# A change to a kernel

A Trainium2 kernel in raw Bass. Each change is traced through the code before it is run; then its result is given, and at the end why.

## The inputs

From the reference program:

~~~python
kernel_name = 'mk_rec_standalone_d1_rec_r8_7b5d07'
_drawn_inputs = setup_inputs
def setup_inputs(seed: int=0):
    np.random.seed(seed)
    _w = jnp.asarray
    def _rec_inputs():
        import jax
        import jax.numpy as jnp
        _rk = jax.random.key(seed)
        r_padded_embeddings = -0.000161372 + 0.999968 * jax.random.normal(jax.random.fold_in(_rk, 1), (512, 200, 128), jnp.float32)
        r_lengths = jax.random.randint(jax.random.fold_in(_rk, 2), (512,), 1, 200, jnp.int32)
        return (r_padded_embeddings, r_lengths)
    r_padded_embeddings, r_lengths = _rec_inputs()
    def _L0_rec_setup():
        import jax, jax.numpy as jnp
        import numpy as np
        LN_EPS = 1e-05
        key = jax.random.key(seed)
        k1, k2, k3 = jax.random.split(key, 3)
        B, L, D = (512, 200, 128)
        padded_embeddings = jax.random.normal(k1, (B, L, D), dtype=jnp.float32)
        lengths = jnp.maximum(jax.random.randint(k2, (B,), 0, L), 1).astype(jnp.int64)
        w_att = jax.random.normal(k3, (D,), dtype=jnp.float32) * (1.0 / np.sqrt(D))
        b_att = jnp.zeros((1,), dtype=jnp.float32)
        ln_gamma = jnp.ones((D,), dtype=jnp.float32)
        ln_beta = jnp.zeros((D,), dtype=jnp.float32)
        return {'padded_embeddings': padded_embeddings, 'lengths': lengths, 'w_att': w_att, 'b_att': b_att, 'ln_gamma': ln_gamma, 'ln_beta': ln_beta}
    _L0_rec_all = _L0_rec_setup()
    _L0_rec_in = {k: v for k, v in _L0_rec_all.items() if k in ('w_att', 'b_att', 'ln_gamma', 'ln_beta')}
    del _L0_rec_all
    return {'r_padded_embeddings': r_padded_embeddings, 'r_lengths': r_lengths, 'L0_rec_w_att': _L0_rec_in['w_att'], 'L0_rec_b_att': _L0_rec_in['b_att'], 'L0_rec_ln_gamma': _L0_rec_in['ln_gamma'], 'L0_rec_ln_beta': _L0_rec_in['ln_beta']}
def setup_inputs(seed=0):
    import zlib
    import numpy as np
    out = dict(_drawn_inputs(seed))
    spreads = {'L0_rec_ln_gamma': (1.0, 0.2), 'L0_rec_ln_beta': (0.0, 0.1)}
    factors = {}
    for name, (base, spread) in spreads.items():
        noise = np.random.default_rng([zlib.crc32(name.encode()), seed]).standard_normal(out[name].shape)
        drawn = base * np.exp(spread * noise) if base else spread * noise
        out[name] = jnp.asarray(drawn.astype(out[name].dtype))
    for name, factor in factors.items():
        out[name] = (out[name] * factor).astype(out[name].dtype)
    return out
~~~

## The kernel

This version passes the check below. Lines that stand in the diff are not repeated here, as marked.

~~~python
from contextlib import ExitStack
import concourse.bass as bass
from concourse import mybir
ALU = mybir.AluOpType
ACT = mybir.ActivationFunctionType
AX_X = mybir.AxisListType.X
F32 = mybir.dt.float32
I32 = mybir.dt.int32
P = 128
LN_EPS = 1e-5
MASKED = -3.0e38
def attention_pool_layernorm(nc, x, lengths, w_att, b_att, ln_gamma, ln_beta, out):
    B, L, D = x.shape
    SEGS = 8
    ROWS = L // SEGS
    TB = P // SEGS
    TILES = B // TB
    PB = 2 * TB
# ... lines 19 to 27 stand in the diff
    with ExitStack() as ctx:
        def sb(name, shape, dt=F32):
            return ctx.enter_context(nc.sbuf_tensor(name, shape, dt))
        def psum(name, shape):
            return ctx.enter_context(nc.psum_tensor(name, shape, F32))
        def sem(name):
            return ctx.enter_context(nc.semaphore(name))
        xs = [sb(f"x_slot{s}", [P, ROWS, D]) for s in range(SLOTS)]
        w_rep = sb("w_rep", [P, D])
        gamma_rep = sb("gamma_rep", [P, D])
        beta_rep = sb("beta_rep", [P, D])
        b_rep = sb("b_rep", [P, 1])
        ident = sb("ident", [P, P])
        sel = sb("sel", [P, 3 * TB])
        fold = sb("fold", [P, PB])
        len_i = sb("len_i", [TILES, TB], I32)
        len_f = sb("len_f", [TILES, TB])
        len_off = sb("len_off", [TILES, TB])
        len_end = sb("len_end", [TILES, TB])
        len_exp = sb("len_exp", [TILES, TB, SEGS])
        len_p = sb("len_p", [P, TILES])
# ... lines 49 to 74 stand in the diff
        len_ps = psum("len_ps", [P, 512])
# ... lines 76 to 93 stand in the diff
        seg_max_turned = sem("seg_max_turned")
        batch_max_ready = sem("batch_max_ready")
        neg_max_spread = sem("neg_max_spread")
        neg_max_turned = sem("neg_max_turned")
# ... lines 98 to 127 stand in the diff
                    load(g, s)
            for g in range(ROUNDS):
                sp.wait_ge(result_ready, g + 1)
                sp.dma_start(out_rounds[g], result[:, g, :]).then_inc(out_written, 16)
# ... lines 132 to 145 stand in the diff
            pool.iota(pos[:, :], pattern=[[1, ROWS]], base=0, channel_multiplier=ROWS,
# ... lines 147 to 402 stand in the diff
    import numpy as _np
    import concourse.bacc as _bacc
    from concourse import mybir as _mybir
    from concourse.bass_utils import run_bass_kernel_spmd as _run
    nc = _bacc.Bacc("TRN2", target_bir_lowering=False, num_devices=1)
    arrays, args = {}, []
    for name in _INS:
        a = _np.ascontiguousarray(inputs[name])
        arrays[f"in_{name}_dram"] = a
        args.append(nc.dram_tensor(f"in_{name}_dram", a.shape, _mybir.dt.from_np(a.dtype), kind="ExternalInput").ap())
    B, _, D = inputs['r_padded_embeddings'].shape
    args.append(nc.dram_tensor("out_dram", (B, D), _mybir.dt.float32, kind="ExternalOutput").ap())
    attention_pool_layernorm(nc, *args)
    r = _run(nc, [arrays], core_ids=[0])
    return r.results[0]["out_dram"]
~~~

## The check

Each version is built for the chip and then run in the instruction-level simulator with its race detector on. The run must end, and the outputs must be finite and agree with the reference within bounds. A version can fail by a data race, a semaphore race, a deadlock, NaN or inf, wrong values, a read of memory that it has not written, or a refusal by the build. The simulator fills memory that was never written with NaN and refuses most reads of bytes that still belong to an earlier tile. The race detector takes semaphore waits and drains, with what follows from them, as order. Queue order serves between TensorE's matmuls and transposes, except in the row-tile case below; on another engine it does not order a compute instruction's write after an earlier compute instruction's read, whatever the distance. It also counts as data races, when nothing orders them, two engines on one PSUM bank and 32-partition quadrant, reads included; two matmuls from different row tiles of one tiling mode into one bank and quadrant; and two Pool instructions in which different Q7 cores both read or both write the same 16 partitions, the cores being counted from each operand's start partition. A wait on an engine's compute instruction covers its earlier compute instructions. Most reads of SBUF or PSUM bytes last written under another tensor's name are refused, padding included.

## Change 1, to the kernel above

~~~diff
--- before.py
+++ after.py
@@ -19,9 +19,10 @@
     GROUPS = P // PB
     SLOTS = 2 * GROUPS
     ROUNDS = TILES // SLOTS
-    DVE_ROWS = 17
-    POOL_ROWS = ROWS - DVE_ROWS
-    assert L % SEGS == 0 and D == P and PB == 32 and TILES % SLOTS == 0
+    BUFS = 4
+    POOL_ROWS = 9
+    HALF = ROWS // 2
+    assert L % SEGS == 0 and D == P and PB == 32 and TILES % SLOTS == 0 and SLOTS % BUFS == 0
     x_tiles = x.rearrange("(t b) (s j) d -> t (b s) (j d)", b=TB, s=SEGS)
     out_rounds = out.rearrange("(g p) d -> g p d", p=P)
     len_tiles = lengths.rearrange("(t b) -> t b", b=TB)
@@ -49,26 +50,24 @@
         pos = sb("pos", [P, ROWS])
         is_pad = sb("is_pad", [P, TILES, ROWS])
         penalty = sb("penalty", [P, TILES, ROWS])
-        dve_prods = sb("dve_prods", [P, 2, DVE_ROWS, D])
-        prods = sb("prods", [P, 2, POOL_ROWS, D])
-        scores = sb("scores", [P, 2, 2, ROWS])
-        masked = sb("masked", [P, 2, 2, ROWS])
-        seg_max = sb("seg_max", [P, 2, 2])
-        batch_max = sb("batch_max", [2, 2, TB])
-        neg_max_exp = sb("neg_max_exp", [2, 2, TB, SEGS])
-        neg_max = sb("neg_max", [P, 2, 2])
-        probs = sb("probs", [P, 2, 2, ROWS])
-        seg_sum = sb("seg_sum", [P, 2, 2])
-        weights = sb("weights", [P, 2, 2, ROWS, PB])
+        dve_prods = sb("dve_prods", [P, 2, ROWS - POOL_ROWS, D])
+        pool_prods = sb("pool_prods", [P, 2, POOL_ROWS, D])
+        scores = sb("scores", [P, BUFS, ROWS])
+        masked = sb("masked", [P, BUFS, ROWS])
+        seg_max = sb("seg_max", [P, BUFS])
+        batch_max = sb("batch_max", [1, BUFS, TB])
+        neg_max_exp = sb("neg_max_exp", [1, BUFS, TB, SEGS])
+        neg_max = sb("neg_max", [P, BUFS])
+        probs = sb("probs", [P, BUFS, ROWS])
+        seg_sum = sb("seg_sum", [P, BUFS])
+        weights = sb("weights", [P, BUFS, ROWS, PB])
         partial = sb("partial", [P, 2, D])
-        inv_sum = sb("inv_sum", [P, 1])
-        pooled = sb("pooled", [P, ROUNDS, D])
+        raw = sb("raw", [P, ROUNDS, D])
         stats = sb("stats", [P, ROUNDS, 6])
         mean_var = sb("mean_var", [P, ROUNDS, 2])
-        var_eps = sb("var_eps", [P, ROUNDS])
+        eps_z2 = sb("eps_z2", [P, ROUNDS])
         std = sb("std", [P, ROUNDS])
         rstd = sb("rstd", [P, ROUNDS])
-        normed = sb("normed", [P, ROUNDS, D])
         scaled = sb("scaled", [P, ROUNDS, D])
         result = sb("result", [P, ROUNDS, D])
         w_ps = psum("w_ps", [P, 512])
@@ -76,18 +75,23 @@
         seg_max_ps = psum("seg_max_ps", [P, 512])
         neg_max_ps = psum("neg_max_ps", [P, 512])
         partial_ps = [psum(f"partial_ps{k}", [P, 512]) for k in range(2)]
-        pooled_ps = psum("pooled_ps", [P, 512])
-        consts_landed = sem("consts_landed")
-        x_landed = [sem(f"x_landed{s}") for s in range(SLOTS)]
-        tiles_summed = sem("tiles_summed")
-        sel_step = sem("sel_step")
+        raw_ps = psum("raw_ps", [P, 512])
+        z_ps = psum("z_ps", [P, 512])
+        w_landed = sem("w_landed")
+        len_landed = sem("len_landed")
+        b_landed = sem("b_landed")
+        gamma_landed = sem("gamma_landed")
+        beta_landed = sem("beta_landed")
+        select_step = sem("select_step")
         consts_made = sem("consts_made")
-        setup_dve = sem("setup_dve")
+        weights_zeroed = sem("weights_zeroed")
+        setup_step = sem("setup_step")
         len_exp_ready = sem("len_exp_ready")
         len_p_ready = sem("len_p_ready")
         w_ps_ready = sem("w_ps_ready")
+        x_landed = [sem(f"x_landed{s}") for s in range(SLOTS)]
+        dve_scores = sem("dve_scores")
         prods_ready = sem("prods_ready")
-        dve_scores = sem("dve_scores")
         act_scores = sem("act_scores")
         masked_ready = sem("masked_ready")
         seg_max_ready = sem("seg_max_ready")
@@ -98,30 +102,41 @@
         neg_max_ready = sem("neg_max_ready")
         probs_ready = sem("probs_ready")
         weights_ready = sem("weights_ready")
+        tiles_summed = sem("tiles_summed")
         partial_copied = sem("partial_copied")
-        pooled_summed = sem("pooled_summed")
-        pooled_read = sem("pooled_read")
-        inv_ready = sem("inv_ready")
-        pooled_ready = sem("pooled_ready")
+        raw_summed = sem("raw_summed")
+        z_summed = sem("z_summed")
+        raw_copied = sem("raw_copied")
         stats_ready = sem("stats_ready")
-        mean_ready = sem("mean_ready")
-        var_ready = sem("var_ready")
+        mean_var_ready = sem("mean_var_ready")
+        eps_z2_ready = sem("eps_z2_ready")
         std_ready = sem("std_ready")
         rstd_ready = sem("rstd_ready")
-        normed_ready = sem("normed_ready")
         scaled_ready = sem("scaled_ready")
         result_ready = sem("result_ready")
         out_written = sem("out_written")
         def row_vector(v):
             return v.rearrange("(o d) -> o d", o=1)
+        def each_step(step, eng):
+            for s in range(SLOTS):
+                step(0, s, lambda back, s=s: (s - back, s - back) if s >= back else None)
+            with eng.Fori(1, ROUNDS) as g:
+                for s in range(SLOTS):
+                    step(g, s, lambda back, g=g, s=s: (SLOTS * g + s - back, (s - back) % SLOTS))
+        LAST = TILES - 1
         block = ctx.enter_context(nc.Block())
         @block.sync
         def _(sp):
             def load(g, s):
                 sp.dma_start(xs[s][:, :, :].rearrange("p j d -> p (j d)"),
                              x_tiles[g * SLOTS + s]).then_inc(x_landed[s], 16)
+            sp.dma_start(w_rep[:, :], row_vector(w_att).broadcast_to([P, D])).then_inc(w_landed, 16)
+            sp.dma_start(len_i[:, :], len_tiles).then_inc(len_landed, 16)
+            sp.dma_start(b_rep[:, :], row_vector(b_att).broadcast_to([P, 1])).then_inc(b_landed, 16)
             for s in range(SLOTS):
                 load(0, s)
+            sp.dma_start(gamma_rep[:, :], row_vector(ln_gamma).broadcast_to([P, D])).then_inc(gamma_landed, 16)
+            sp.dma_start(beta_rep[:, :], row_vector(ln_beta).broadcast_to([P, D])).then_inc(beta_landed, 16)
             with sp.Fori(1, ROUNDS) as g:
                 for s in range(SLOTS):
                     sp.wait_ge(tiles_summed, (g - 1) * SLOTS + s + 1)
@@ -132,14 +147,14 @@
             sp.wait_ge(out_written, 16 * ROUNDS)
         @block.gpsimd
         def _(pool):
-            pool.memset(ident[:, :], 1.0).then_inc(sel_step, 1)
-            pool.memset(sel[:, :], 1.0).then_inc(sel_step, 1)
-            pool.wait_ge(sel_step, 2)
+            pool.memset(ident[:, :], 1.0).then_inc(select_step, 1)
+            pool.memset(sel[:, :], 1.0).then_inc(select_step, 1)
+            pool.wait_ge(select_step, 2)
             pool.affine_select(out=ident[:, :], in_=ident[:, :], compare_op=ALU.is_equal, fill=0.0, base=0,
                                pattern=[[-1, P]], channel_multiplier=1).then_inc(consts_made, 1)
             pool.affine_select(out=sel[:, :], in_=sel[:, :], compare_op=ALU.is_ge, fill=0.0, base=SEGS * TB,
-                               pattern=[[-SEGS, 3 * TB]], channel_multiplier=1).then_inc(sel_step, 1)
-            pool.wait_ge(sel_step, 3)
+                               pattern=[[-SEGS, 3 * TB]], channel_multiplier=1).then_inc(select_step, 1)
+            pool.wait_ge(select_step, 3)
             pool.affine_select(out=sel[:, :], in_=sel[:, :], compare_op=ALU.is_ge, fill=0.0,
                                base=SEGS - 1 - SEGS * TB,
                                pattern=[[SEGS, 3 * TB]], channel_multiplier=-1).then_inc(consts_made, 1)
@@ -147,256 +162,250 @@
                       allow_small_or_imprecise_dtypes=True).then_inc(consts_made, 1)
             pool.iota(len_off[:, :], pattern=[[L, TB]], base=0, channel_multiplier=0,
                       allow_small_or_imprecise_dtypes=True).then_inc(consts_made, 1)
-            pool.memset(weights[:, :, :, :, :].rearrange("p a b j c -> p (a b j c)"), 0.0).then_inc(consts_made, 1)
-            def multiply(g, i, k, first):
-                s = 2 * i + k
+            pool.memset(weights[:, :, :, :].rearrange("p b j c -> p (b j c)"), 0.0).then_inc(weights_zeroed, 1)
+            pool.wait_ge(consts_made, 4)
+            pool.wait_ge(weights_zeroed, 1)
+            pool.wait_ge(w_landed, 16)
+            def multiply(g, s, two_back):
                 pool.wait_ge(x_landed[s], 16 * (g + 1))
-                if s == 0 and first:
-                    pool.wait_ge(consts_landed, 80)
-                if s >= 2 or not first:
-                    pool.wait_ge(act_scores, SLOTS * g + s - 1)
-                pool.tensor_tensor(prods[:, k, :, :], xs[s][:, DVE_ROWS:ROWS, :],
+                if two_back:
+                    pool.wait_ge(act_scores, two_back[0] + 1)
+                pool.tensor_tensor(pool_prods[:, s % 2, :, :], xs[s][:, 0:POOL_ROWS, :],
                                    w_rep[:, :].unsqueeze(1).to_broadcast([P, POOL_ROWS, D]),
                                    ALU.mult).then_inc(prods_ready, 1)
-            def spread(n, par, first):
-                if first:
-                    pool.wait_ge(consts_made, 5)
-                pool.wait_ge(probs_ready, n + 1)
-                for k in range(2):
-                    pool.tensor_tensor(
-                        weights[:, par, k, :, k * TB:(k + 1) * TB],
-                        probs[:, par, k, :].unsqueeze(2).to_broadcast([P, ROWS, TB]),
-                        sel[:, TB:2 * TB].unsqueeze(1).to_broadcast([P, ROWS, TB]),
-                        ALU.mult).then_inc(weights_ready, 1)
-            def round_(g, first):
-                for i in range(GROUPS):
-                    multiply(g, i, 0, first)
-                    multiply(g, i, 1, first)
-                    if i > 0 or not first:
-                        n = GROUPS * g + i - 1
-                        if i >= 3 or not first:
-                            pool.wait_ge(tiles_summed, 2 * (n - 1))
-                        spread(n, (i - 1) % 2, first)
-            round_(0, True)
-            with pool.Fori(1, ROUNDS) as g:
-                round_(g, False)
-            pool.wait_ge(tiles_summed, 2 * (GROUPS * ROUNDS - 2))
-            spread(GROUPS * ROUNDS - 1, 1, False)
+            def spread(t, s, reused):
+                b, half = s % BUFS, s % 2
+                pool.wait_ge(probs_ready, t + 1)
+                if reused:
+                    pool.wait_ge(tiles_summed, t - BUFS + 1)
+                pool.tensor_tensor(
+                    weights[:, b, :, half * TB:(half + 1) * TB],
+                    probs[:, b, :].unsqueeze(2).to_broadcast([P, ROWS, TB]),
+                    sel[:, TB:2 * TB].unsqueeze(1).to_broadcast([P, ROWS, TB]),
+                    ALU.mult).then_inc(weights_ready, 1)
+            def step(g, s, back):
+                multiply(g, s, back(2))
+                if back(2):
+                    spread(*back(2), reused=back(2 + BUFS) is not None)
+            each_step(step, pool)
+            for t in (LAST - 1, LAST):
+                spread(t, t % SLOTS, True)
         @block.scalar
         def _(act):
-            act.dma_start(w_rep[:, :], row_vector(w_att).broadcast_to([P, D])).then_inc(consts_landed, 16)
-            act.dma_start(len_i[:, :], len_tiles).then_inc(consts_landed, 16)
-            act.dma_start(b_rep[:, :], row_vector(b_att).broadcast_to([P, 1])).then_inc(consts_landed, 16)
-            act.dma_start(gamma_rep[:, :], row_vector(ln_gamma).broadcast_to([P, D])).then_inc(consts_landed, 16)
-            act.dma_start(beta_rep[:, :], row_vector(ln_beta).broadcast_to([P, D])).then_inc(consts_landed, 16)
-            act.wait_ge(consts_landed, 80)
+            act.wait_ge(w_landed, 16)
             act.copy(w_ps[:, 0:D], w_rep[:, :]).then_inc(w_ps_ready, 1)
-            def sum_rows(g, i, k, first, lo, hi):
-                s = 2 * i + k
-                if lo == 0:
-                    act.wait_ge(prods_ready, SLOTS * g + s + 1)
-                    if k == 0 and (i >= 2 or not first):
-                        act.wait_ge(masked_ready, GROUPS * g + i - 1)
-                for r in range(lo, hi):
-                    done = act.activation(prods[:, k, r, :], prods[:, k, r, :], ACT.Copy,
-                                          accum_out=scores[:, i % 2, k, DVE_ROWS + r:DVE_ROWS + r + 1])
-                    if r == POOL_ROWS - 1:
+            def sum_rows(s, lo, hi):
+                for j in range(lo, hi):
+                    done = act.activation(pool_prods[:, s % 2, j, :], pool_prods[:, s % 2, j, :], ACT.Copy,
+                                          accum_out=scores[:, s % BUFS, j:j + 1])
+                    if j == POOL_ROWS - 1:
                         done.then_inc(act_scores, 1)
-            def spread_max(n, par):
-                act.wait_ge(batch_max_ready, n + 1)
-                act.activation(neg_max_exp[:, par, :, :],
-                               batch_max[:, par, :].unsqueeze(2).to_broadcast([2, TB, SEGS]),
+            def spread_max(t, s):
+                b = s % BUFS
+                act.wait_ge(batch_max_ready, t + 1)
+                act.activation(neg_max_exp[:, b, :, :], batch_max[:, b, :].unsqueeze(2).to_broadcast([1, TB, SEGS]),
                                ACT.Copy, scale=-1.0).then_inc(neg_max_spread, 1)
-            def exponentials(n, par):
-                act.wait_ge(neg_max_turned, n + 1)
-                act.copy(neg_max[:, par, :], neg_max_ps[:, 0:2]).then_inc(neg_max_ready, 1)
-                act.wait_ge(neg_max_ready, n + 1)
-                for k in range(2):
-                    done = act.activation(probs[:, par, k, :], masked[:, par, k, :], ACT.Exp,
-                                          bias=neg_max[:, par, k:k + 1], accum_out=seg_sum[:, par, k:k + 1])
-                done.then_inc(probs_ready, 1)
-            def copy_partial(n, par):
-                act.wait_ge(tiles_summed, 2 * n + 2)
+            def exponentials(t, s):
+                b = s % BUFS
+                act.wait_ge(neg_max_turned, t + 1)
+                act.copy(neg_max[:, b:b + 1], neg_max_ps[:, 0:1]).then_inc(neg_max_ready, 1)
+                act.wait_ge(neg_max_ready, t + 1)
+                act.activation(probs[:, b, :], masked[:, b, :], ACT.Exp, bias=neg_max[:, b:b + 1],
+                               accum_out=seg_sum[:, b:b + 1]).then_inc(probs_ready, 1)
+            def copy_partial(t, s):
+                par = (s // 2) % 2
+                act.wait_ge(tiles_summed, t + 2)
                 act.copy(partial[:, par, :], partial_ps[par][:, 0:D]).then_inc(partial_copied, 1)
-            half = POOL_ROWS // 2
-            def round_(g, first):
-                for i in range(GROUPS):
-                    n = GROUPS * g + i
-                    before = i > 0 or not first
-                    if i >= 2 or not first:
-                        copy_partial(n - 2, i % 2)
-                    sum_rows(g, i, 0, first, 0, POOL_ROWS)
-                    sum_rows(g, i, 1, first, 0, half)
-                    if before:
-                        spread_max(n - 1, (i - 1) % 2)
-                    sum_rows(g, i, 1, first, half, POOL_ROWS)
-                    if before:
-                        exponentials(n - 1, (i - 1) % 2)
-            round_(0, True)
-            with act.Fori(1, ROUNDS) as g:
-                round_(g, False)
-            last = GROUPS * ROUNDS - 1
-            copy_partial(last - 1, 0)
-            spread_max(last, 1)
-            exponentials(last, 1)
-            for g in range(ROUNDS):
-                if g == ROUNDS - 1:
-                    copy_partial(last, 1)
-                act.wait_ge(var_ready, g + 1)
-                act.activation(std[:, g:g + 1], var_eps[:, g:g + 1], ACT.Sqrt).then_inc(std_ready, 1)
+            def step(g, s, back):
+                act.wait_ge(prods_ready, SLOTS * g + s + 1)
+                if back(BUFS):
+                    act.wait_ge(masked_ready, back(BUFS)[0] + 1)
+                sum_rows(s, 0, 2)
+                if back(1):
+                    spread_max(*back(1))
+                sum_rows(s, 2, 5)
+                if back(1):
+                    exponentials(*back(1))
+                sum_rows(s, 5, POOL_ROWS)
+                if s % 2 == 0 and back(4):
+                    copy_partial(*back(4))
+                if s == 3 and back(SLOTS):
+                    square_z(g - 1)
+            def square_z(g):
+                act.wait_ge(z_summed, GROUPS * (g + 1))
+                act.activation(eps_z2[:, bass.ds(g, 1)], z_ps[:, 0:1], ACT.Square,
+                               scale=LN_EPS ** 0.5).then_inc(eps_z2_ready, 1)
+            each_step(step, act)
+            spread_max(LAST, LAST % SLOTS)
+            exponentials(LAST, LAST % SLOTS)
+            copy_partial(LAST - 3, (LAST - 3) % SLOTS)
+            def deviation(g):
+                act.wait_ge(eps_z2_ready, g + 1)
+                act.wait_ge(mean_var_ready, g + 1)
+                act.activation(std[:, g:g + 1], mean_var[:, g, 1:2], ACT.Sqrt,
+                               bias=eps_z2[:, g:g + 1]).then_inc(std_ready, 1)
+            for g in range(ROUNDS - 1):
+                deviation(g)
+            square_z(ROUNDS - 1)
+            copy_partial(LAST - 1, (LAST - 1) % SLOTS)
+            deviation(ROUNDS - 1)
         @block.tensor
         def _(pe):
-            pe.wait_ge(consts_made, 5)
+            pe.wait_ge(consts_made, 4)
             pe.wait_ge(len_exp_ready, 1)
             pe.matmul(len_ps[:, 0:TILES], len_exp[:, :, :].rearrange("t b s -> t (b s)"),
                       ident[0:TILES, 0:TILES], start=True, stop=True).then_inc(len_p_ready, 1)
-            def pair(g, i, first):
-                n = GROUPS * g + i
-                par = i % 2
-                pe.wait_ge(seg_max_ready, n + 1)
-                pe.matmul(seg_max_ps[0:2, 0:P], seg_max[:, par, :], ident[:, :],
+            def turn_max(t, s):
+                pe.wait_ge(seg_max_ready, t + 1)
+                pe.matmul(seg_max_ps[0:1, 0:P], seg_max[:, s % BUFS:s % BUFS + 1], ident[:, :],
                           start=True, stop=True).then_inc(seg_max_turned, 1)
-                pe.wait_ge(neg_max_spread, n + 1)
-                pe.matmul(neg_max_ps[:, 0:2], neg_max_exp[:, par, :, :].rearrange("t b s -> t (b s)"),
-                          ident[0:2, 0:2], start=True, stop=True).then_inc(neg_max_turned, 1)
-                for m in range(2 * ROWS):
-                    k, j = divmod(m, ROWS)
+            def turn_back(t, s):
+                pe.wait_ge(neg_max_spread, t + 1)
+                pe.matmul(neg_max_ps[:, 0:1], neg_max_exp[:, s % BUFS, :, :].rearrange("o b s -> o (b s)"),
+                          ident[0:1, 0:1], start=True, stop=True).then_inc(neg_max_turned, 1)
+            def weighted_sums(t, s, lo, hi):
+                if lo == 0:
+                    pe.wait_ge(weights_ready, t + 1)
+                for j in range(lo, hi):
+                    m = (s % 2) * ROWS + j
                     q = m % GROUPS
-                    if j == 0:
-                        pe.wait_ge(weights_ready, SLOTS * g + 2 * i + k + 1)
-                    done = pe.matmul(partial_ps[par][PB * q:PB * (q + 1), 0:D], weights[:, par, k, j, :],
-                                     xs[2 * i + k][:, j, :], start=(m < GROUPS), stop=(m >= 2 * ROWS - GROUPS))
+                    done = pe.matmul(partial_ps[(s // 2) % 2][PB * q:PB * (q + 1), 0:D], weights[:, s % BUFS, j, :],
+                                     xs[s][:, j, :], start=(m < GROUPS), stop=(m >= 2 * ROWS - GROUPS))
                     if j == ROWS - 1:
                         done.then_inc(tiles_summed, 1)
-                if i == 0 and not first:
-                    pe.wait_ge(pooled_read, g)
-                pe.wait_ge(partial_copied, n + 1)
-                rows = slice(PB * i, PB * (i + 1))
-                pe.matmul(pooled_ps[rows, 0:D], fold[:, :], partial[:, par, :], start=True, stop=True)
-                pe.matmul(pooled_ps[rows, D:D + 1], sel[:, TB:3 * TB], seg_sum[:, par, 0:1],
-                          start=True, stop=False)
-                pe.matmul(pooled_ps[rows, D:D + 1], sel[:, 0:2 * TB], seg_sum[:, par, 1:2],
-                          start=False, stop=True).then_inc(pooled_summed, 1)
-            for i in range(GROUPS):
-                pair(0, i, True)
-            with pe.Fori(1, ROUNDS) as g:
-                for i in range(GROUPS):
-                    pair(g, i, False)
+            def sum_z(s):
+                rows, b = slice(PB * (s // 2), PB * (s // 2 + 1)), s % BUFS
+                pe.matmul(z_ps[rows, 0:1], sel[:, TB:3 * TB], seg_sum[:, b:b + 1], start=True, stop=False)
+                pe.matmul(z_ps[rows, 0:1], sel[:, 0:2 * TB], seg_sum[:, b + 1:b + 2],
+                          start=False, stop=True).then_inc(z_summed, 1)
+            def fold_groups(pair, s):
+                rows, par = slice(PB * (s // 2), PB * (s // 2 + 1)), (s // 2) % 2
+                pe.wait_ge(partial_copied, pair + 1)
+                pe.matmul(raw_ps[rows, 0:D], fold[:, :], partial[:, par, :],
+                          start=True, stop=True).then_inc(raw_summed, 1)
+            def step(g, s, back):
+                if back(3):
+                    weighted_sums(*back(3), HALF, ROWS)
+                if back(1):
+                    turn_max(*back(1))
+                    turn_back(*back(1))
+                if back(2):
+                    weighted_sums(*back(2), 0, HALF)
+                if s % 2 == 0 and back(4):
+                    if s == 4 and back(SLOTS):
+                        pe.wait_ge(raw_copied, g)
+                        pe.wait_ge(eps_z2_ready, g)
+                    sum_z(back(4)[1])
+                    fold_groups(GROUPS * g + s // 2 - 2, back(4)[1])
+            each_step(step, pe)
+            weighted_sums(LAST - 2, (LAST - 2) % SLOTS, HALF, ROWS)
+            weighted_sums(LAST - 1, (LAST - 1) % SLOTS, 0, HALF)
+            turn_max(LAST, LAST % SLOTS)
+            weighted_sums(LAST - 1, (LAST - 1) % SLOTS, HALF, ROWS)
+            turn_back(LAST, LAST % SLOTS)
+            sum_z((LAST - 3) % SLOTS)
+            fold_groups(TILES // 2 - 2, (LAST - 3) % SLOTS)
+            weighted_sums(LAST, LAST % SLOTS, 0, ROWS)
+            sum_z((LAST - 1) % SLOTS)
+            fold_groups(TILES // 2 - 1, (LAST - 1) % SLOTS)
         @block.vector
         def _(dve):
-            dve.wait_ge(consts_landed, 80)
-            dve.wait_ge(consts_made, 5)
-            dve.tensor_copy(len_f[:, :], len_i[:, :]).then_inc(setup_dve, 1)
+            dve.wait_ge(len_landed, 16)
+            dve.wait_ge(consts_made, 4)
+            dve.tensor_copy(len_f[:, :], len_i[:, :]).then_inc(setup_step, 1)
             dve.tensor_reduce(fold[:, :], ident[:, :].rearrange("p (q c) -> p c q", q=GROUPS), AX_X,
-                              ALU.add).then_inc(setup_dve, 1)
-            dve.wait_ge(setup_dve, 2)
-            dve.tensor_tensor(len_end[:, :], len_f[:, :], len_off[:, :], ALU.add).then_inc(setup_dve, 1)
-            dve.wait_ge(setup_dve, 3)
+                              ALU.add).then_inc(setup_step, 1)
+            dve.wait_ge(setup_step, 2)
+            dve.tensor_tensor(len_end[:, :], len_f[:, :], len_off[:, :], ALU.add).then_inc(setup_step, 1)
+            dve.wait_ge(setup_step, 3)
             dve.tensor_copy(len_exp[:, :, :],
                             len_end[:, :].unsqueeze(2).to_broadcast([TILES, TB, SEGS])).then_inc(len_exp_ready, 1)
             dve.wait_ge(len_p_ready, 1)
-            dve.tensor_copy(len_p[:, :], len_ps[:, 0:TILES]).then_inc(setup_dve, 1)
-            dve.wait_ge(setup_dve, 4)
+            dve.tensor_copy(len_p[:, :], len_ps[:, 0:TILES]).then_inc(setup_step, 1)
+            dve.wait_ge(setup_step, 4)
             dve.tensor_tensor(is_pad[:, :, :], pos[:, :].unsqueeze(1).to_broadcast([P, TILES, ROWS]),
                               len_p[:, :].unsqueeze(2).to_broadcast([P, TILES, ROWS]),
-                              ALU.is_ge).then_inc(setup_dve, 1)
-            dve.wait_ge(setup_dve, 5)
+                              ALU.is_ge).then_inc(setup_step, 1)
+            dve.wait_ge(setup_step, 5)
+            dve.wait_ge(b_landed, 16)
             dve.tensor_scalar(penalty[:, :, :], is_pad[:, :, :], MASKED, b_rep[:, 0:1],
-                              ALU.mult, ALU.add).then_inc(setup_dve, 1)
-            dve.wait_ge(setup_dve, 6)
+                              ALU.mult, ALU.add).then_inc(setup_step, 1)
+            dve.wait_ge(setup_step, 6)
             dve.wait_ge(w_ps_ready, 1)
-            def score_rows(g, i, k, lo, hi, first):
-                if lo == 0:
-                    dve.wait_ge(x_landed[2 * i + k], 16 * (g + 1))
-                    if i > 0 or not first:
-                        dve.wait_ge(dve_scores, SLOTS * g + 2 * i + k - 1)
+            def score_rows(s, lo, hi):
                 for j in range(lo, hi):
-                    done = dve.tensor_tensor_reduce(dve_prods[:, k, j, :], xs[2 * i + k][:, j, :], w_ps[:, 0:D],
-                                                    1.0, 0.0, ALU.mult, ALU.add,
-                                                    scores[:, i % 2, k, j:j + 1])
-                    if j == DVE_ROWS - 1:
+                    done = dve.tensor_tensor_reduce(dve_prods[:, s % 2, j - POOL_ROWS, :], xs[s][:, j, :],
+                                                    w_ps[:, 0:D], 1.0, 0.0, ALU.mult, ALU.add,
+                                                    scores[:, s % BUFS, j:j + 1])
+                    if j == ROWS - 1:
                         done.then_inc(dve_scores, 1)
-            def mask(g, i, n, par):
-                dve.wait_ge(dve_scores, 2 * n + 2)
-                dve.wait_ge(act_scores, 2 * n + 2)
-                t = SLOTS * g + 2 * i
-                dve.tensor_tensor(masked[:, par, :, :], scores[:, par, :, :], penalty[:, bass.ds(t, 2), :],
+            def mask(t, s):
+                b = s % BUFS
+                dve.wait_ge(dve_scores, t + 1)
+                dve.wait_ge(act_scores, t + 1)
+                dve.tensor_tensor(masked[:, b:b + 1, :], scores[:, b:b + 1, :], penalty[:, bass.ds(t, 1), :],
                                   ALU.add).then_inc(masked_ready, 1)
-            def segment_max(n, par):
-                dve.wait_ge(masked_ready, n + 1)
-                dve.tensor_reduce(seg_max[:, par, :], masked[:, par, :, :], AX_X, ALU.max).then_inc(seg_max_ready, 1)
-            def across_segments(n, par):
-                dve.wait_ge(seg_max_turned, n + 1)
-                dve.tensor_reduce(batch_max[:, par, :],
-                                  seg_max_ps[0:2, 0:P].rearrange("t (b s) -> t b s", s=SEGS),
+            def segment_max(t, s):
+                b = s % BUFS
+                dve.wait_ge(masked_ready, t + 1)
+                dve.tensor_reduce(seg_max[:, b:b + 1], masked[:, b, :], AX_X, ALU.max).then_inc(seg_max_ready, 1)
+            def across_segments(t, s):
+                dve.wait_ge(seg_max_turned, t + 1)
+                dve.tensor_reduce(batch_max[:, s % BUFS, :],
+                                  seg_max_ps[0:1, 0:P].rearrange("o (b s) -> o b s", s=SEGS),
                                   AX_X, ALU.max).then_inc(batch_max_ready, 1)
-            def invert_sums(g):
-                dve.wait_ge(pooled_summed, GROUPS * (g + 1))
-                dve.reciprocal(inv_sum[:, :], pooled_ps[:, D:D + 1]).then_inc(inv_ready, 1)
-            def divide(g):
-                dve.wait_ge(inv_ready, g + 1)
-                dve.tensor_scalar(pooled[:, bass.ds(g, 1), :].rearrange("p o d -> p (o d)"),
-                                  pooled_ps[:, 0:D], inv_sum[:, 0:1], None,
-                                  ALU.mult).then_inc(pooled_read, 1)
+            def step(g, s, back):
+                dve.wait_ge(x_landed[s], 16 * (g + 1))
+                if back(2):
+                    dve.wait_ge(dve_scores, back(2)[0] + 1)
+                lo = POOL_ROWS
+                score_rows(s, lo, lo + 6)
+                if back(1):
+                    mask(*back(1))
+                score_rows(s, lo + 6, lo + 8)
+                if back(1):
+                    segment_max(*back(1))
+                score_rows(s, lo + 8, lo + 12)
+                if back(1):
+                    across_segments(*back(1))
+                score_rows(s, lo + 12, ROWS)
+                if s == 3 and back(SLOTS):
+                    dve.wait_ge(raw_summed, GROUPS * g)
+                    dve.bn_stats(stats[:, bass.ds(g - 1, 1), :].rearrange("p o d -> p (o d)"),
+                                 raw_ps[:, 0:D]).then_inc(stats_ready, 1)
+                    dve.tensor_copy(raw[:, bass.ds(g - 1, 1), :].rearrange("p o d -> p (o d)"),
+                                    raw_ps[:, 0:D]).then_inc(raw_copied, 1)
+            each_step(step, dve)
+            mask(LAST, LAST % SLOTS)
+            segment_max(LAST, LAST % SLOTS)
+            across_segments(LAST, LAST % SLOTS)
             def moments(g):
-                dve.wait_ge(pooled_read, g + 1)
-                dve.bn_stats(stats[:, bass.ds(g, 1), :].rearrange("p o d -> p (o d)"),
-                             pooled[:, bass.ds(g, 1), :].rearrange("p o d -> p (o d)")).then_inc(stats_ready, 1)
-            def round_(g, first):
-                for i in range(GROUPS):
-                    before = i > 0 or not first
-                    n = GROUPS * g + i - 1
-                    par = (i - 1) % 2
-                    score_rows(g, i, 0, 0, 8, first)
-                    if before:
-                        if i > 0:
-                            mask(g, i - 1, n, par)
-                        else:
-                            mask(g - 1, GROUPS - 1, n, par)
-                    score_rows(g, i, 0, 8, 10, first)
-                    if before:
-                        segment_max(n, par)
-                    score_rows(g, i, 0, 10, DVE_ROWS, first)
-                    if before:
-                        across_segments(n, par)
-                    score_rows(g, i, 1, 0, DVE_ROWS, first)
-                    if i == 1 and not first:
-                        invert_sums(g - 1)
-                    if i == 1 and not first:
-                        divide(g - 1)
-                        moments(g - 1)
-            round_(0, True)
-            with dve.Fori(1, ROUNDS) as g:
-                round_(g, False)
-            last = GROUPS * ROUNDS - 1
-            mask(ROUNDS - 1, GROUPS - 1, last, 1)
-            segment_max(last, 1)
-            across_segments(last, 1)
-            def variance(g):
                 dve.wait_ge(stats_ready, g + 1)
-                dve.bn_aggr(mean_var[:, g, :], stats[:, g, :]).then_inc(mean_ready, 1)
-                dve.wait_ge(mean_ready, g + 1)
-                dve.tensor_scalar(var_eps[:, g:g + 1], mean_var[:, g, 1:2], LN_EPS, None,
-                                  ALU.add).then_inc(var_ready, 1)
+                dve.bn_aggr(mean_var[:, g, :], stats[:, g, :]).then_inc(mean_var_ready, 1)
+            def centre(g, r):
+                dve.wait_ge(mean_var_ready, g + 1)
+                dve.scalar_tensor_tensor(scaled[:, g, :], r, mean_var[:, g, 0:1], gamma_rep[:, :],
+                                         ALU.subtract, ALU.mult).then_inc(scaled_ready, 1)
             def normalise(g):
                 dve.wait_ge(std_ready, g + 1)
                 dve.reciprocal(rstd[:, g:g + 1], std[:, g:g + 1]).then_inc(rstd_ready, 1)
                 dve.wait_ge(rstd_ready, g + 1)
-                dve.tensor_scalar(normed[:, g, :], pooled[:, g, :], mean_var[:, g, 0:1], rstd[:, g:g + 1],
-                                  ALU.subtract, ALU.mult).then_inc(normed_ready, 1)
-                dve.wait_ge(normed_ready, g + 1)
-                dve.tensor_tensor(scaled[:, g, :], normed[:, g, :], gamma_rep[:, :], ALU.mult).then_inc(scaled_ready, 1)
                 dve.wait_ge(scaled_ready, g + 1)
-                dve.tensor_tensor(result[:, g, :], scaled[:, g, :], beta_rep[:, :], ALU.add).then_inc(result_ready, 1)
+                dve.scalar_tensor_tensor(result[:, g, :], scaled[:, g, :], rstd[:, g:g + 1], beta_rep[:, :],
+                                         ALU.mult, ALU.add).then_inc(result_ready, 1)
+            dve.wait_ge(gamma_landed, 16)
+            dve.wait_ge(beta_landed, 16)
+            dve.wait_ge(raw_copied, ROUNDS - 1)
             for g in range(ROUNDS - 1):
-                variance(g)
+                moments(g)
+                centre(g, raw[:, g, :])
             for g in range(ROUNDS - 1):
                 normalise(g)
             g = ROUNDS - 1
-            invert_sums(g)
-            divide(g)
+            dve.wait_ge(raw_summed, TILES // 2)
+            dve.bn_stats(stats[:, g, :], raw_ps[:, 0:D]).then_inc(stats_ready, 1)
             moments(g)
-            variance(g)
+            centre(g, raw_ps[:, 0:D])
             normalise(g)
 _INS = ['r_padded_embeddings', 'r_lengths', 'L0_rec_w_att', 'L0_rec_b_att', 'L0_rec_ln_gamma', 'L0_rec_ln_beta']
 def kernel(**inputs):
~~~

### Trace

1. Hunks in order.
- Constants: BUFS=4, POOL_ROWS=9, HALF=12; ROWS=25, TB=16, TILES=32, PB=32, GROUPS=4, SLOTS=8, ROUNDS=4.
- SBUF: per-tile buffers by s%4; dve_prods [P,2,16,D], pool_prods [P,2,9,D]; new raw, eps_z2.
- PSUM: pooled_ps becomes raw_ps and z_ps; one semaphore per constant DMA.
- each_step helper with back(); constant loads move to SP.
- sel_step renamed; Pool: weights_zeroed, multiply/spread per tile.
- ACT: per-tile steps, square_z, deviation.
- PE: turn_max, turn_back, split weighted_sums, sum_z, fold_groups.
- DVE: per-tile steps, bn_stats on raw_ps, centre/normalise.

2. Space. PSUM: w_ps, len_ps, seg_max_ps, neg_max_ps, two partial_ps, raw_ps, z_ps = 8 banks, fits exactly. SBUF per partition: xs 102400, dve_prods 16384, pool_prods 9216, weights 12800, remainder under 20 KiB; far below the limit. Each DMA semaphore has one transfer in flight.

3. Order of one tile t. Pool multiply(t) in step t; ACT and DVE score in step t; DVE step t+1: mask, segment_max, across_segments; PE step t+1: turn_max, turn_back; ACT step t+1: spread_max, exponentials; Pool step t+2: spread; PE step t+2: rows 0..11, step t+3: rows 12..24 and tiles_summed=t+1. ACT step s even: copy_partial(t-4) waits tiles_summed ≥ t-2, tile t-3, finished at the head of PE step t. PE step t starts after step t-1, which needs ACT step t-1 and Pool step t-1 only. No cycle. SP reload of slot s for tile t+8 waits tiles_summed ≥ t+1, given in PE step t+3. Pool spread(t) waits tiles_summed ≥ t-3 (tile t-4, PE step t-1): met.

4. Cycle at round edges? DVE step 11 waits raw_summed ≥ 4: folds occur at PE steps 4, 6, 8, 10, so 4 at step 10. ACT step 11 square_z(0) waits z_summed ≥ 4, also step 10. PE step 12 waits raw_copied ≥ 1 and eps_z2_ready ≥ 1, both from step 11. Step 4 has back(8)=None and skips them. Epilogue: PE turn_max(31), turn_back(31) pair with DVE and ACT tails; fold_groups(14) waits partial_copied ≥ 15; ACT copies at steps 4..30 give 14, copy_partial(28) gives 15 after tiles_summed ≥ 30, raised by `weighted_sums(LAST - 2, ...)`. Met.

5. ACT tail order: deviation(0..2), then `square_z(ROUNDS - 1)`, then `copy_partial(LAST - 1, ...)`. square_z(3) waits z_summed ≥ 16. PE tail: `sum_z((LAST - 1) % SLOTS)` comes before fold_groups(15), needs only weighted_sums(31), whose weights_ready ≥ 32 needs probs_ready 32, raised earlier by exponentials(31). sum_z count: 14 in steps plus 2 = 16. deviation(g) needs mean_var_ready g+1: DVE moments(0..2) after across_segments(31), waiting on raw_copied ≥ 3 from step 27. normalise(0..2) needs std_ready ≤ 3. Then copy_partial(30) waits tiles_summed ≥ 32, fold_groups(15) gives raw_summed 16. No deadlock.

6. seg_sum reuse. sum_z(t-4) at PE step t reads seg_sum[b], [b+1] with b=t%4; exponentials(t) rewrites seg_sum[t%4] in ACT step t+1 after neg_max_turned ≥ t+1, raised in PE step t+1, after sum_z in step t; the wait covers earlier PE instructions. Read-after-write: weights_ready waits carry probs_ready of tiles t-4, t-3. Closed.

7. partial_ps write after read. Pair n (tiles 2n, 2n+1) uses bank n%2. Pair n+2 first writes in PE step 2n+6, rows 0..11. ACT copies pair n in step 2n+4; PE fold_groups in step 2n+4 waits partial_copied ≥ n+1. Closed. partial SBUF: copy of pair n+2 waits tiles_summed ≥ 2n+6, raised in PE step 2n+8, after fold n. Closed. Flags: start for m<4 on even tiles, one quadrant each; the first 12 rows include m=0..3.

8. raw_ps and z_ps. Round g-1 folds end at step 8g+2; readers in step 8g+3; next writes in step 8g+4 behind `raw_copied` and `eps_z2_ready`. raw_copied follows bn_stats on DVE, covering it. The rows for steps 8g, 8g+2 use s=4, 6 of the earlier round: quadrants 2, 3, correct. z_ps read only by ACT, raw_ps only by DVE. Closed.

9. seg_max_ps: turn_max(t+1) waits seg_max_ready ≥ t+2, segment_max(t+1) comes after across_segments(t) on DVE; covered. neg_max_ps: turn_back(t+1) waits neg_max_spread ≥ t+2, after the ACT copy of t. batch_max[b] rewrite at t+4: seg_max_turned t+5 follows PE's wait on neg_max_spread t+1. neg_max_exp likewise through batch_max_ready. seg_max rewrite at t+4: DVE waited seg_max_turned t+1. The new [1,128]×[1,1] matmul is a row tile at partition 0, as is each one into that bank.

10. scores[b]. ACT rewrite at t+4 waits masked_ready ≥ t+1. DVE rewrite at step t+4: segment_max(t) waited masked_ready ≥ t+1 in step t+1. Closed. masked[b] rewrite, mask(t+4) in step t+5, against Exp(t) in ACT step t+1: waits act_scores ≥ t+5, later on ACT; covered. Against segment_max(t): dve_scores wait covers. probs[b] rewrite Exp(t+4): neg_max_turned t+5 follows PE's weights_ready ≥ t+1 wait in step t+2. neg_max[b]: `neg_max_ready` wait of t+1 covers Exp(t).

11. Products. pool_prods[s%2] rewrite waits act_scores ≥ t-1, tile t-2 done. dve_prods waits dve_scores ≥ t-1. xs reload: tiles_summed t+1 follows weights_ready, probs_ready, mask(t), both score counts. Closed. weights: buffer b always has half b%2; the other half keeps the memset zero, ordered by `weights_zeroed` on Pool. `reused` for t=4: back(6) at step 6 exists; t=3 at step 5 none. Correct.

12. Loop specifics. Inside Fori, `if back(..)` tests a tuple; square_z(g-1) and bass.ds with g-1 mirror dynamic indices. square_z is defined before each_step calls step. `fold_groups(GROUPS*g + s//2 - 2)`: step 8 gives pair 2, tile 4: correct.

13. Values. raw = z·pooled; var_raw + eps·z² under Sqrt gives z·sqrt(var+eps); Square of (sqrt(eps)·z) is eps·z². (raw−mean)·gamma·rstd + beta matches. sum_z puts the even tile in rows 0..15 via sel[16:48], odd in 16..31 via sel[0:32]. Fully masked segments give exp(-3e38 − max)=0; z ≥ 1. eps_z2 read in deviation waits eps_z2_ready; centre waits mean_var_ready; centre(3) has one PSUM tensor input. raw read after raw_copied ≥ 3. bn_stats(3) on raw_ps waits raw_summed ≥ 16. ACT's b, gamma, beta waits moved to their readers on DVE.

14. w_ps is read only by DVE after w_ps_ready. PE reads sel and ident after consts_made ≥ 4, fold through len_exp_ready.

15. Weighing. No certain fault appears in the printed lines. The riskiest new access is the seg_sum read in sum_z against the rewrite by exponentials, closed by `act.wait_ge(neg_max_turned, t + 1)`; next the raw_ps/z_ps rewrite, closed by the two waits at s == 4. The forecast is a pass.

Verdict before the run: it passes the check (chance of passing: 80 in 100).

### Result

The version passed the check.

## Why change 1 passed

A near version failed with a data race:

~~~text
PsumBankConflict: PSUM bank conflict (core 0): Activation READ(raw_ps) and the earlier DVE READ(raw_ps) both use PSUM bank 6, partitions 0-31, and nothing orders them: the earlier instruction is DVE instruction #1146 and engine Activation is only synchronized with DVE instructions through #1138.
Prior Instruction I-1737 : DVE BNStats wait:S[raw_summed]>=16 out=[dt.float32@stats_set+18:[[24, 128], [1, 6]]] in=[dt.float32@raw_ps_set:[[512, 128], [1, 128]]]  update:S[stats_ready]++1
[cut]
~~~

From that version to this one (the hunks that bear on the fault; 3 others are left out):

~~~diff
--- before.py
+++ after.py
@@ -77,4 +77,5 @@
         partial_ps = [psum(f"partial_ps{k}", [P, 512]) for k in range(2)]
         raw_ps = psum("raw_ps", [P, 512])
+        z_ps = psum("z_ps", [P, 512])
         w_landed = sem("w_landed")
         len_landed = sem("len_landed")
@@ -105,4 +106,5 @@
         partial_copied = sem("partial_copied")
         raw_summed = sem("raw_summed")
+        z_summed = sem("z_summed")
         raw_copied = sem("raw_copied")
         stats_ready = sem("stats_ready")
@@ -228,20 +230,24 @@
                 if s % 2 == 0 and back(4):
                     copy_partial(*back(4))
+                if s == 3 and back(SLOTS):
+                    square_z(g - 1)
+            def square_z(g):
+                act.wait_ge(z_summed, GROUPS * (g + 1))
+                act.activation(eps_z2[:, bass.ds(g, 1)], z_ps[:, 0:1], ACT.Square,
+                               scale=LN_EPS ** 0.5).then_inc(eps_z2_ready, 1)
             each_step(step, act)
             spread_max(LAST, LAST % SLOTS)
             exponentials(LAST, LAST % SLOTS)
             copy_partial(LAST - 3, (LAST - 3) % SLOTS)
-            def deviation(g, z):
-                act.activation(eps_z2[:, g:g + 1], z, ACT.Square, scale=LN_EPS ** 0.5).then_inc(eps_z2_ready, 1)
+            def deviation(g):
                 act.wait_ge(eps_z2_ready, g + 1)
                 act.wait_ge(mean_var_ready, g + 1)
                 act.activation(std[:, g:g + 1], mean_var[:, g, 1:2], ACT.Sqrt,
                                bias=eps_z2[:, g:g + 1]).then_inc(std_ready, 1)
-            act.wait_ge(raw_copied, ROUNDS - 1)
             for g in range(ROUNDS - 1):
-                deviation(g, raw[:, g, D:D + 1])
+                deviation(g)
+            square_z(ROUNDS - 1)
             copy_partial(LAST - 1, (LAST - 1) % SLOTS)
-            act.wait_ge(raw_summed, TILES // 2)
-            deviation(ROUNDS - 1, raw_ps[:, D:D + 1])
+            deviation(ROUNDS - 1)
         @block.tensor
         def _(pe):
@@ -268,12 +274,14 @@
                     if j == ROWS - 1:
                         done.then_inc(tiles_summed, 1)
+            def sum_z(s):
+                rows, b = slice(PB * (s // 2), PB * (s // 2 + 1)), s % BUFS
+                pe.matmul(z_ps[rows, 0:1], sel[:, TB:3 * TB], seg_sum[:, b:b + 1], start=True, stop=False)
+                pe.matmul(z_ps[rows, 0:1], sel[:, 0:2 * TB], seg_sum[:, b + 1:b + 2],
+                          start=False, stop=True).then_inc(z_summed, 1)
             def fold_groups(pair, s):
-                i, par, b = s // 2, (s // 2) % 2, s % BUFS
-                rows = slice(PB * i, PB * (i + 1))
+                rows, par = slice(PB * (s // 2), PB * (s // 2 + 1)), (s // 2) % 2
                 pe.wait_ge(partial_copied, pair + 1)
-                pe.matmul(raw_ps[rows, 0:D], fold[:, :], partial[:, par, :], start=True, stop=True)
-                pe.matmul(raw_ps[rows, D:D + 1], sel[:, TB:3 * TB], seg_sum[:, b:b + 1], start=True, stop=False)
-                pe.matmul(raw_ps[rows, D:D + 1], sel[:, 0:2 * TB], seg_sum[:, b + 1:b + 2],
-                          start=False, stop=True).then_inc(raw_summed, 1)
+                pe.matmul(raw_ps[rows, 0:D], fold[:, :], partial[:, par, :],
+                          start=True, stop=True).then_inc(raw_summed, 1)
             def step(g, s, back):
                 if back(3):
@@ -287,4 +295,6 @@
                     if s == 4 and back(SLOTS):
                         pe.wait_ge(raw_copied, g)
+                        pe.wait_ge(eps_z2_ready, g)
+                    sum_z(back(4)[1])
                     fold_groups(GROUPS * g + s // 2 - 2, back(4)[1])
             each_step(step, pe)
@@ -294,6 +304,8 @@
             weighted_sums(LAST - 1, (LAST - 1) % SLOTS, HALF, ROWS)
             turn_back(LAST, LAST % SLOTS)
+            sum_z((LAST - 3) % SLOTS)
             fold_groups(TILES // 2 - 2, (LAST - 3) % SLOTS)
             weighted_sums(LAST, LAST % SLOTS, 0, ROWS)
+            sum_z((LAST - 1) % SLOTS)
             fold_groups(TILES // 2 - 1, (LAST - 1) % SLOTS)
         @block.vector
~~~

The tightest place is the last round's read of PSUM. In the near version z lived in column D of `raw_ps`. After `raw_summed` reached 16, ACT ran Square on `raw_ps[:, D:D + 1]`, its only read of that tensor, while DVE ran `bn_stats` on `raw_ps[:, 0:D]` (I-1737, wait `raw_summed>=16`). Both engines waited on PE and neither waited on the other, so the message names bank 6, partitions 0-31.

The deciding rule: two engines on one bank and 32-partition quadrant conflict unless ordered, reads and disjoint columns included. The message states this conflict. The Trainium skill, page "PSUM — Partial Sum Buffer", reports it measured on trn2 for a ScalarE read against a VectorE read, with status 1004 and wrong data.

Here `z_ps = psum("z_ps", [P, 512])` gives z its own bank, the eighth. `sum_z` writes it and `square_z` reads it after `act.wait_ge(z_summed, GROUPS * (g + 1))`. ACT never reads `raw_ps` and DVE never reads `z_ps`. PE's rewrite for the next round waits at `s == 4` on `raw_copied` and `eps_z2_ready`. After the 16th `z_summed` increment PE writes only `raw_ps`. A run on a chip: not run.

The trace in hindsight. Step 8 decided it: "z_ps read only by ACT, raw_ps only by DVE", with the two waits at `s == 4`. Step 15 ranked `seg_sum` first; the near run failed on `raw_ps`.

False steps, none affecting the outcome:
- Step 2, "remainder under 20 KiB": the other buffers sum to 20664 bytes, above 20480.
- Step 2, "Each DMA semaphore has one transfer in flight": the four stores share `out_written` with no wait on it between them (each waits only on `result_ready`), safe because the one wait is for `16 * ROUNDS` = 64.
- Step 3, "needs ACT step t-1 and Pool step t-1 only": `turn_max` also waits on DVE's `seg_max_ready`.

The pass settles that the build accepts step 12's dynamic indices.

To carry over. When a change gives a PSUM tensor readers on two engines, check that they use different banks or quadrants, or that one waits on the other. A shared wait on the matmul's semaphore does not order them, and the unrolled tail needs this check apart from the loop.
